# A change to a kernel

A Trainium2 kernel in raw Bass. Each change is traced through the code before it is run; then its result is given, and at the end why.

## The inputs

The reference program's inputs, by name, type and shape:

~~~text
x: float32 [8, 1024, 512]
cond_1024: float32 [8, 512]
L0_cond_base_layer: float32 [512, 512]
L0_cond_w1: float32 [512, 512]
L0_cond_b1: float32 [512]
L0_cond_w2: float32 [512, 8192]
L0_cond_b2: float32 [8192]
L0_cond_ln_g: float32 [512]
L0_cond_ln_b: float32 [512]
L1_cond_weight: float32 [512, 512]
~~~

## The kernel

This version passes the check below. Parts that the changes do not touch are left out, as marked.

~~~python
from contextlib import ExitStack
import concourse.bass as bass
from concourse import mybir
ALU = mybir.AluOpType
ACT = mybir.ActivationFunctionType
F32 = mybir.dt.float32
F32R = mybir.dt.float32r
P = 128
B = 8
T = 1024
D = 512
RANK = 8
KC = D // P
HALVES = 2
TH = T // HALVES
UNITS = 16
STORED = 5
BANKS = 4
RTMP = 2
LN_EPS = 1e-5
# ... lines 21 to 27 stand in the diff
    ctx = ExitStack()
    with ctx:
        def sb(name, shape, dt=F32):
            return ctx.enter_context(nc.sbuf_tensor(name, shape, dt))
        def sem(name):
# ... lines 33 to 45 stand in the diff
        ysb = sb("ysb", [P, KC, 64])
# ... lines 47 to 55 stand in the diff
        dts = sb("dts", [P, B, KC])
        dinv = sb("dinv", [P, B, KC])
        lns = sb("lns", [P, 16, KC * B])
        cond = cond_prm[:, 0:KC * B].rearrange("p (k b) -> p k b", k=KC)
        prm = cond_prm[:, KC * B:].rearrange("p (i k) -> p i k", i=3)
        wms, w1sq, w0raw = base[:, 2], base[:, 3], base[:, 4]
        ysq, ae = [base[:, 1, 2, i * P:(i + 1) * P].rearrange("p (k c) -> p k c", k=KC) for i in range(2)]
        d2_rows, h_rows = base[:, 1, 2, 2 * P:3 * P], base[:, 1, 2, 3 * P:4 * P]
        b2s = base[0:16, 1, 3, :]
# ... lines 65 to 79 stand in the diff
        w0n_loaded = sem("w0n_loaded")
# ... lines 81 to 87 stand in the diff
        mask_ready = sem("mask_ready")
        ys_ready = sem("ys_ready")
        w1sq_ready = sem("w1sq_ready")
# ... lines 91 to 104 left out
        first_fixed = sem("first_fixed")
# ... lines 106 to 113 left out
        r_used = sem("r_used")
# ... lines 115 to 117 left out
        r_lo = sem("r_lo")
        tile_done = sem("tile_done")
        bank_free = sem("bank_free")
# ... lines 121 to 134 left out
        ac_done = sem("ac_done")
        p_summed = sem("p_summed")
        p_hi = sem("p_hi")
# ... lines 138 to 148 stand in the diff
            if b == 0:
                return
            if b > STORED:
                engine.wait_ge(r_used, 3 * b)
            elif kc < KC - 1:
                engine.wait_ge(r_used, 3 * (b - 1) + kc + 1)
            else:
                engine.wait_ge(tile_done, b * KC)
        block = ctx.enter_context(nc.Block())
        @block.sync
        def _(sp):
            def load_w2(unit):
                at = unit % STREAMS
                if unit >= STREAMS:
# ... lines 163 to 174 stand in the diff
            sp.dma_start(w0raw[:, 1], w0T[:, 1]).then_inc(w0_loaded[1], 16)
            for kc in range(2, KC):
                sp.dma_start(w1s[:, kc], w1n[:, kc]).then_inc(w1_loaded[kc], 16)
            for kc in range(2, KC):
                sp.dma_start(w0raw[:, kc], w0T[:, kc]).then_inc(w0_loaded[kc], 16)
            sp.dma_start(wms, wm).then_inc(wm_loaded, 16)
            sp.dma_start(b2s, b2q).then_inc(b2_loaded, 16)
            for unit in range(UNITS):
# ... lines 183 to 216 stand in the diff
                for g in range(2):
                    for q in range(2):
                        src = ident[:, q * 64:(q + 1) * 64].rearrange("p (r b) -> p r b", b=B)[:, :, 4 * g:4 * g + 4]
                        dst = perm[:, 2 * c + g].rearrange("p (u v r b) -> p u v r b", u=2, v=2, b=4)
# ... lines 221 to 226 stand in the diff
                    pool.wait_ge(squared, 1)
                else:
                    pool.wait_ge(squared, 2)
                if b == 2:
# ... lines 231 to 236 stand in the diff
        def _(act):
            nc.scalar.dma_start(w0raw[:, 0], w0T[:, 0]).then_inc(w0_loaded[0], 16)
            act.wait_ge(pool_step, 1)
            nc.scalar.activation(lns[:, 15, 0:1], ones[:, 0:1], ACT.Sqrt)
            def w0_high(kc):
                act.wait_ge(w0_eyed, kc + 1)
                nc.scalar.copy(w0s[:, 0, kc], w0raw[:, kc]).then_inc(w0_hi, 1)
            def r_high(b, kc):
                act.wait_ge(r_eyed, b * KC + kc + 1)
                rs_free(act, b, kc)
                nc.scalar.copy(rs[:, kc, 0], rtmp[:, kc % RTMP]).then_inc(r_hi, 1)
            def evacuate_base(b, chunks=range(KC)):
                for cc in chunks:
                    act.wait_ge(tile_done, b * KC + cc + 1)
                    nc.scalar.copy(base[:, b, cc, :], tiles[cc][:]).then_inc(bank_free, 1)
# ... lines 252 to 272 left out
            nc.scalar.activation(lns[:, 15, 0:1], ones[:, 0:1], ACT.Gelu)
            act.wait_ge(h_done, 1)
            nc.scalar.copy(h_rows, aux[1][:, P:2 * P]).then_inc(h_copied, 1)
            r_high(1, 0)
            r_high(1, 1)
# ... lines 278 to 281 left out
            r_high(1, 2)
            r_high(1, 3)
            for b in (1, 2):
                for kc in range(KC - 1):
                    r_high(b + 1, kc)
                evacuate_base(b)
# ... lines 288 to 314 stand in the diff
            nc.scalar.copy(asp[64:128, :], ab[64:128, :]).then_inc(a_hi, 1)
            evacuate_base(3)
            r_high(4, 3)
            act.wait_ge(c_done, 1)
            nc.scalar.copy(c_part, aux[1][64:128, :]).then_inc(c_halved, 1)
            act.wait_ge(c_step, 1)
            nc.scalar.copy(csp[0:64, :], ct).then_inc(c_hi, 1)
            squared_rows(asq, 0, acc2, 1)
# ... lines 323 to 371 stand in the diff
            def step(instruction):
                small[0] += 1
                instruction.then_inc(ln_step, 1)
# ... lines 375 to 384 left out
            def turned(i):
                return aux[0][:, i * P:(i + 1) * P].rearrange("p (k c) -> p k c", k=KC)[:, :, 0:B]
# ... lines 387 to 415 left out
            def r_scale(b, kc):
                n = b * KC + kc
                slot = rtmp[:, kc % RTMP]
# ... lines 419 to 433 left out
            def r_build(b):
                r_scale(b, 0)
                r_scale(b, 1)
                r_low(b, 0)
                r_scale(b, 2)
                r_low(b, 1)
                r_scale(b, 3)
                r_low(b, 2)
                r_low(b, 3)
# ... lines 443 to 490 left out
            nc.vector.tensor_tensor(by_chunk(11), turned(2), prm[:, 0].to_broadcast([P, KC, B]),
                                    ALU.add).then_inc(z_ready, 1)
            dve.wait_ge(h_ready, 1)
            dve.wait_ge(consts_ready, 4)
            for u in range(4):
                nc.vector.tensor_tensor(hz[:, u], lns[:, 15].rearrange("p (k o b) -> p k o b", k=KC, o=1)
                                        .to_broadcast([P, KC, 4, B]),
                                        eye4[:, u].rearrange("p (o r c) -> p o r c", o=1, c=1)
                                        .to_broadcast([P, KC, 4, B]), ALU.mult).then_inc(hz_ready, 1)
            r_scale(1, 3)
            r_low(1, 2)
            r_low(1, 3)
# ... lines 503 to 509 stand in the diff
            r_scale(4, 0)
            r_scale(4, 1)
# ... lines 512 to 515 left out
            def fix_first(cc):
                dve.wait_ge(w0n_loaded, 16)
                blk = w0nat[:, cc, cc * P:(cc + 1) * P]
                nc.vector.scalar_tensor_tensor(blk, ident[:], 2.0, blk, ALU.mult, ALU.add).then_inc(first_fixed, 1)
                dve.wait_ge(first_fixed, 3 * cc + 1)
                dve.wait_ge(spread_done, 1)
                nc.vector.tensor_tensor(w0nat[:, cc], spare[:], w0nat[:, cc], ALU.mult).then_inc(first_fixed, 1)
# ... lines 523 to 533 stand in the diff
                                               by[:].rearrange("p b (k o) -> p k o b", o=1)
                                               .to_broadcast([P, KC, RANK, B]), ALU.mult)
            dve.wait_ge(acc2_steps, UNITS + 1)
            nc.vector.tensor_copy(ab, acc2[:]).then_inc(ab_ready, 1)
            r_low(4, 2)
            dve.wait_ge(a_hi, 2)
            nc.vector.tensor_tensor(asp[64:128, :], ab[64:128, :], asp[64:128, :].bitcast(F32),
                                    ALU.subtract).then_inc(a_lo, 1)
            dve.wait_ge(bt_done, 1)
            columns(ysb, ys).then_inc(cols_ready, 1)
            columns(dib, dinv).then_inc(cols_ready, 1)
            fix_first(0)
            r_low(4, 3)
            dve.wait_ge(c_halved, 1)
            nc.vector.tensor_tensor(ct, aux[1][0:64, :], c_part, ALU.add).then_inc(c_step, 1)
# ... lines 549 to 588 stand in the diff
            def warm_up(n):
                for _ in range(n):
                    nc.tensor.matmul(tiles[BANKS - 1][:, 0:P], ones[:], ones[:], start=True, stop=True)
            def narrow(at, small, wide, ready=None):
                for kc in range(KC):
                    if ready:
                        pe.wait_ge(ready, kc + 1)
                    for g in range(KC):
                        last = nc.tensor.matmul(aux[1][32 * g:32 * g + 32, at * P:(at + 1) * P], small[:, kc],
                                                wide[:, kc, g * P:(g + 1) * P], start=kc == 0, stop=kc == KC - 1,
                                                skip_group_check=True)
                return last
            warm_up(6)
            pe.wait_ge(ln_step, 1)
            nc.tensor.matmul(aux[0][:, 0:B], ones[:], lns[:, 14, 0:B], start=True, stop=True).then_inc(sum_done, 1)
# ... lines 604 to 609 left out
            def w2_unit():
# ... lines 611 to 614 left out
                for g in range(4):
                    last = nc.tensor.matmul(acc2[32 * g:32 * g + 32, :], hz[:, u // 4, u % 4], streams[u % STREAMS][:, g, :],
                                            start=False, stop=True, skip_group_check=True)
                last.then_inc(acc2_steps, 1)
            def first_base(between):
                for kc in range(KC):
                    for u, v in ((0, 0), (1, 0), (0, 1)):
# ... lines 622 to 628 left out
                        for cc in range(KC):
                            last = nc.tensor.matmul(tiles[cc][:], w0s[:, u, kc, cc * P:(cc + 1) * P], rs[:, kc, v],
# ... lines 631 to 634 left out
                        if kc < KC - 1 and v:
                            last.then_inc(r_used, 1)
                        between(kc, u, v)
            def base_tiles(b, between):
                for kc in range(KC):
                    pe.wait_ge(r_lo, b * KC + kc + 1)
                    for cc in range(KC):
                        if kc == 0:
                            pe.wait_ge(bank_free, b * KC + cc + 1 - BANKS)
                        cols = slice(cc * P, (cc + 1) * P)
                        for u, v in ((0, 0), (0, 1), (1, 0)):
                            last = nc.tensor.matmul(tiles[cc][:], w0s[:, u, kc, cols], rs[:, kc, v],
                                                    start=kc == 0 and (u, v) == (0, 0),
                                                    stop=kc == KC - 1 and (u, v) == (1, 0))
                        if kc == KC - 1:
                            last.then_inc(tile_done, 1)
# ... lines 651 to 676 stand in the diff
                if (kc, u, v) == (1, 0, 1):
                    pe.wait_ge(ysq_ready, 1)
                    narrow(0, ysq, w1sq, ready=w1sq_ready).then_inc(d2_done, 1)
                elif (kc, u, v) == (2, 0, 0):
                    pe.wait_ge(d2_copied, 1)
                    pe.wait_ge(consts_ready, 1)
                    nc.tensor.transpose(aux[0][:, P:2 * P], d2_rows, ident[:]).then_inc(d2_turned, 1)
                elif (kc, u, v) == (2, 0, 1):
# ... lines 685 to 687 left out
                elif (kc, u, v) == (3, 1, 0):
                    pe.wait_ge(h_copied, 1)
                    nc.tensor.transpose(aux[0][:, 2 * P:3 * P], h_rows, ident[:]).then_inc(h_turned, 1)
            def with_w2(b, kc):
# ... lines 692 to 698 stand in the diff
                    for c in range(KC):
                        last = nc.tensor.matmul(spare[:, c * P:(c + 1) * P], ones[:], d_spread[:, c], start=True,
                                                stop=True)
                    last.then_inc(spread_done, 1)
                for _ in range(W2_AFTER.get((b, kc), 0)):
                    w2_unit()
                if (b, kc) == (3, 3):
                    pe.wait_ge(ab_ready, 1)
                    for c in range(KC):
                        last = nc.tensor.transpose(aux[0][:, c * 64:(c + 1) * 64], ab[0:64, c * P:(c + 1) * P],
                                                   ident[0:64, 0:64])
                    last.then_inc(bt_done, 1)
# ... lines 711 to 713 left out
            def with_chain(kc):
                if kc == 0:
# ... lines 716 to 721 left out
                    for i in range(2):
                        for g in range(2):
                            c = 2 * g + i
                            last = nc.tensor.matmul(aux[1][64 * g:64 * g + 64, c * P:(c + 1) * P], dib[:, c],
# ... lines 726 to 730 left out
                elif kc == 1:
# ... lines 732 to 734 left out
                    permute(aux[0], 3, csp)
            for kc in range(KC):
                pe.wait_ge(r_lo, 4 * KC + kc + 1)
                if kc == KC - 1:
                    pe.wait_ge(squared, 4)
                for cc in range(KC):
                    if kc == 0:
                        pe.wait_ge(bank_free, 3 * KC + cc + 1)
                    cols = slice(cc * P, (cc + 1) * P)
                    for u, v in ((0, 0), (0, 1), (1, 0)):
                        last = nc.tensor.matmul(tiles[cc][:], w0s[:, u, kc, cols], rs[:, kc, v],
                                                start=kc == 0 and (u, v) == (0, 0), stop=False)
                    if kc == KC - 1:
                        rank_tile(0, cc, start=False).then_inc(tile_done, 1)
# ... lines 749 to 779 stand in the diff
    from concourse.bass_utils import run_bass_kernel_spmd
    def chunked(a):
# ... lines 782 to 785 left out
    x = a["x"].reshape(B, HALVES, TH, 2, 2, P)
    x = np.ascontiguousarray(x.transpose(0, 1, 3, 5, 4, 2))
    w2 = a["L0_cond_w2"].reshape(KC, P, 2, D, 2, 4)[:, :, ::-1]
    w2 = np.ascontiguousarray(w2.transpose(5, 0, 1, 2, 4, 3)).reshape(UNITS, P, 4, D)
    b2 = np.ascontiguousarray(a["L0_cond_b2"].reshape(2, D, RANK)[::-1].transpose(0, 2, 1)).reshape(16, D)
    arrays = {
        "xT": x,
# ... lines 793 to 807 left out
~~~

## The check

Each version is built for the chip and then run in the instruction-level simulator with its race detector on. The run must end, and the outputs must be finite and agree with the reference within bounds. A version can fail by a data race, a semaphore race, a deadlock, NaN or inf, wrong values, a read of memory that it has not written, or a refusal by the build. The simulator fills memory that was never written with NaN and refuses most reads of bytes that still belong to an earlier tile.

## Change 1, to the kernel above

~~~diff
--- before.py
+++ after.py
@@ -21,7 +21,19 @@
 D_EPS = 1e-8
 YS_SCALE = float(D) ** -0.5
 STREAMS = 5
-PAIRS = 8
+PAIRS = 4
+RAW = 6
+X_RING = 4
+Q_RING = 8
+FAST = (2, 4)
+STEPS = (("a11", "b11", 0, True), ("a12", "b21", 2, True), ("s2", "t2", 0, False), ("s3", "t3", 2, True),
+         ("s1", "t1", 0, False), ("s4", "b22", 0, False), ("a22", "t4", 2, False))
+X_STEP = {x: j for j, (_, x, _, _) in enumerate(STEPS)}
+Q_STEP = {q: j for j, (q, _, _, _) in enumerate(STEPS)}
+X_QUARTER = {"b11": (0, 0), "b21": (0, 1), "b12": (1, 0), "b22": (1, 1)}
+X_LAST = {(0, 0): "t1", (0, 1): "t4", (1, 0): "t3", (1, 1): "b22"}
+X_HOME = {"b11": (0, 0), "b21": (0, 1), "b22": (1, 1), "t1": (0, 0), "t3": (1, 0), "t4": (0, 1), "t2": "sum"}
+Q_HOME = {"a11": (0, 0), "a12": (0, 1), "a22": (1, 1), "s2": (0, 0), "s3": (1, 0), "s4": (0, 1), "s1": "sum"}
 ORDER = (1, 2, 3, 4, 0, 5, 6, 7)
 W2_AFTER = {(1, 0): 3, (1, 2): 3, (2, 0): 3, (2, 2): 3, (3, 0): 4}
 def cond_residual_kernel(nc, xT, condp, w0T, w0n, w1n, wm, w2u, b2q, out):
@@ -33,13 +45,13 @@
             return ctx.enter_context(nc.semaphore(name))
         base = sb("base", [P, STORED, KC, D])
         w0s = sb("w0s", [P, 2, KC, D], F32R)
-        qs = sb("qs", [P, 2, 2, KC, D], F32R)
+        qs = sb("qs", [P, Q_RING, 2, D], F32R)
         rs = sb("rs", [P, KC, 2, D], F32R)
         w1s = sb("w1s", [P, KC, D])
         rtmp = sb("rtmp", [P, RTMP, D])
         stream = sb("stream", [P, 4, KC, D])
         xr = sb("xr", [P, 2, 2, TH])
-        xs = sb("xs", [P, HALVES, 2, KC, TH], F32R)
+        xs = sb("xs", [P, X_RING, 2, 2, TH], F32R)
         asq = sb("asq", [P, 2, D], F32R)
         csq = sb("csq", [P, 2, D], F32R)
         amk = sb("amk", [P, 2, D], F32R)
@@ -47,9 +59,8 @@
         dib = sb("dib", [P, KC, 64])
         ones = sb("ones", [P, P])
         ident = sb("ident", [P, P])
-        sel2 = sb("sel2", [16, P])
         eye4 = sb("eye4", [P, 4, 4])
-        sel3 = sb("sel3", [P, 32, 4])
+        q_sum = sb("q_sum", [P, 2, 2 * P])
         mask = sb("mask", [P, 2, 4])
         cond_prm = sb("cond_prm", [P, KC * B + 3 * KC])
         ys = sb("ys", [P, B, KC])
@@ -65,15 +76,19 @@
         hz = base[:, 3, 0, :].rearrange("p (u k r b) -> p u k r b", u=4, k=KC, r=4)
         d_spread = base[:, 3, 3, :].rearrange("p (k n) -> p k n", k=KC)
         w0nat = base[:, 4]
-        asp, csp = qs[:, 1, 0, 0], qs[:, 1, 0, 1]
-        perm = qs[:, 1, 0, 2].rearrange("p (o m) -> p o m", o=4)
-        pairs = stream[:].rearrange("p s (q o) n -> p (s q) o n", q=2)
+        asp, csp = qs[:, 4, 0], qs[:, 4, 1]
+        perm = qs[:, 5, 0].rearrange("p (o m) -> p o m", o=4)
+        sel3 = ysb[:, 0:2].rearrange("p k (q b) -> p (k q) b", b=4)
+        sel2 = dib[0:16, 0:2].rearrange("p k c -> p (k c)")
+        pairs = stream[:, 0:2].rearrange("p s (q o) n -> p (s q) o n", q=2)
+        raw = [xr[:, 0], xr[:, 1], stream[:, 2, 0:2], stream[:, 2, 2:4], stream[:, 3, 0:2], stream[:, 3, 2:4]]
         streams = [stream[:, i] for i in range(4)] + [xr[:].rearrange("p c k n -> p (c k) n")]
         ab, ct, c_part = stream[:, 0, 0], stream[0:64, 0, 1], stream[0:64, 0, 2]
         tiles = [ctx.enter_context(nc.psum_tensor(f"tile{i}", [P, D], F32)) for i in range(BANKS)]
         acc2 = ctx.enter_context(nc.psum_tensor("acc2", [P, D], F32))
         spare = ctx.enter_context(nc.psum_tensor("spare", [P, D], F32))
         aux = [ctx.enter_context(nc.psum_tensor(f"aux{i}", [P, D], F32)) for i in range(2)]
+        ranks = [aux[0], aux[1], acc2, spare]
         cond_loaded = sem("cond_loaded")
         w1_loaded = [sem(f"w1_loaded{i}") for i in range(KC)]
         w0_loaded = [sem(f"w0_loaded{i}") for i in range(KC)]
@@ -81,7 +96,7 @@
         wm_loaded = sem("wm_loaded")
         b2_loaded = sem("b2_loaded")
         w2_loaded = [sem(f"w2_loaded{i}") for i in range(STREAMS)]
-        x_loaded = [sem(f"x_loaded{i}") for i in range(2)]
+        x_loaded = [sem(f"x_loaded{i}") for i in range(RAW)]
         stored = [sem(f"stored{i}") for i in range(PAIRS)]
         consts_ready = sem("consts_ready")
         pool_step = sem("pool_step")
@@ -138,11 +153,63 @@
         p_lo = sem("p_lo")
         x_hi = sem("x_hi")
         x_lo = sem("x_lo")
+        x_stepped = sem("x_stepped")
+        q_stepped = sem("q_stepped")
+        block_out = sem("block_out")
         EARLY = STORED * KC
-        def main_tile(b, h, o):
-            return EARLY + (b * HALVES + h) * KC + o
-        def x_unit(b, h, cp):
-            return (b * HALVES + h) * 2 + cp
+        x_op, q_op, tile_no, act_no, dve_no, raw_no, x_used, q_used, raw_used = {}, {}, {}, {}, {}, {}, [], [], []
+        loads, raw_loads = [0] * RAW, {}
+        n_tile, n_act, n_dve = EARLY, EARLY - KC, 0
+        for b in range(B):
+            if b in FAST:
+                for j, (q, x, _, _) in enumerate(STEPS):
+                    x_op[b, x], q_op[b, q] = len(x_used), len(q_used)
+                    x_used.append(n_tile + 2 * j + 2)
+                    q_used.append(n_tile + 2 * j + 2)
+                    for m in range(2):
+                        tile_no[b, j, m] = n_tile + 2 * j + m + 1
+                n_tile += 2 * len(STEPS)
+                for i, name in enumerate(("a", "b", "c", "c12")):
+                    for m in range(2):
+                        act_no[b, name, m] = n_act + 2 * i + m + 1
+                for i, name in enumerate(("c11", "c22", "c21")):
+                    for m in range(2):
+                        n_dve += 1
+                        dve_no[b, name, m] = n_dve
+            else:
+                for h in range(HALVES):
+                    for cp in range(2):
+                        x_op[b, (h, cp)] = len(x_used)
+                        x_used.append(n_tile + (h + 1) * KC)
+                    for o in range(KC):
+                        tile_no[b, h, o] = n_tile + h * KC + o + 1
+                        act_no[b, h, o] = n_act + h * KC + o + 1
+                for cc in range(KC):
+                    q_op[b, cc] = len(q_used)
+                    q_used.append(n_tile + HALVES * KC)
+                n_tile += HALVES * KC
+            n_act += HALVES * KC
+            for h in range(HALVES):
+                for cp in range(2):
+                    r = len(raw_used)
+                    raw_no[b, (h, cp)] = r
+                    loads[r % RAW] += 1
+                    raw_loads[b, (h, cp)] = loads[r % RAW]
+                    raw_used.append(x_op[b, X_LAST[h, cp] if b in FAST else (h, cp)] + 1)
+            if b in FAST:
+                raw_no[b, "sum"] = len(raw_used)
+                raw_used.append(x_op[b, "t2"] + 1)
+        def x_raw(b, home):
+            return raw[raw_no[b, home] % RAW]
+        def x_slot(b, x):
+            return xs[:, x_op[b, x] % X_RING]
+        def q_slot(b, q):
+            return qs[:, q_op[b, q] % Q_RING]
+        def q_raw(b, home):
+            if home == "sum":
+                return q_sum[:]
+            i, j = home
+            return base[:, b - 1, 2 * j:2 * j + 2, 2 * P * i:2 * P * i + 2 * P]
         def keep(b, cc):
             return (b - 1) * KC + cc + 1
         def rs_free(engine, b, kc):
@@ -163,12 +230,12 @@
                     sp.wait_ge(acc2_steps, 1 + unit - STREAMS + 1)
                 sp.dma_start(streams[at], w2u[unit]).then_inc(w2_loaded[at], 16)
             def load_x(b, h, cp):
-                n = x_unit(b, h, cp)
-                if n >= 2:
-                    sp.wait_ge(x_lo, n - 1)
+                r = raw_no[b, (h, cp)]
+                if r >= RAW:
+                    sp.wait_ge(x_lo, raw_used[r - RAW])
                 else:
                     sp.wait_ge(acc2_steps, 1 + UNITS - 1)
-                sp.dma_start(xr[:, cp], xT[b, h, cp]).then_inc(x_loaded[cp], 16)
+                sp.dma_start(raw[r % RAW], xT[b, h, cp]).then_inc(x_loaded[r % RAW], 16)
             sp.dma_start(cond_prm[:], condp).then_inc(cond_loaded, 16)
             sp.dma_start(w1s[:, 0], w1n[:, 0]).then_inc(w1_loaded[0], 16)
             sp.dma_start(w1s[:, 1], w1n[:, 1]).then_inc(w1_loaded[1], 16)
@@ -183,34 +250,29 @@
                 load_w2(unit)
             sp.wait_ge(w0_lo, KC)
             sp.dma_start(w0nat, w0n).then_inc(w0n_loaded, 16)
-            for cp in range(2):
-                load_x(0, 0, cp)
-            for cp in range(2):
-                load_x(0, 1, cp)
             for b in range(B):
                 for h in range(HALVES):
-                    if b + 1 < B:
-                        for cp in range(2):
-                            load_x(b + 1, h, cp)
+                    for cp in range(2):
+                        load_x(b, h, cp)
             for i in range(PAIRS):
-                sp.wait_ge(stored[i], 16 * (B * KC // PAIRS + (i == PAIRS - 1)))
+                sp.wait_ge(stored[i], 16 * (B + (i == PAIRS - 1)))
         @block.gpsimd
         def _(pool):
             nc.gpsimd.memset(ones[:], 1.0).then_inc(pool_step, 1)
             nc.gpsimd.memset(base[:, 1, 2, 0:2 * P], 0.0).then_inc(pool_step, 1)
-            nc.gpsimd.memset(sel3[:], 0.0).then_inc(pool_step, 1)
+            nc.gpsimd.memset(sel3, 0.0).then_inc(pool_step, 1)
             nc.gpsimd.memset(eye4[:], 0.0).then_inc(pool_step, 1)
             pool.wait_ge(pool_step, 4)
             nc.gpsimd.affine_select(out=ident[:], in_=ones[:], compare_op=ALU.is_equal, fill=0.0, base=0,
                                     pattern=[[-1, P]], channel_multiplier=1).then_inc(consts_ready, 1)
-            nc.gpsimd.affine_select(out=sel3[:], in_=sel3[:], compare_op=ALU.not_equal, fill=1.0, base=0,
+            nc.gpsimd.affine_select(out=sel3, in_=sel3, compare_op=ALU.not_equal, fill=1.0, base=0,
                                     pattern=[[-4, 32], [-1, 4]], channel_multiplier=1).then_inc(consts_ready, 1)
             nc.gpsimd.affine_select(out=eye4[:], in_=eye4[:], compare_op=ALU.not_equal, fill=1.0, base=0,
                                     pattern=[[-1, 4], [1, 4]], channel_multiplier=0).then_inc(consts_ready, 1)
-            nc.gpsimd.affine_select(out=sel2[:], in_=ones[0:16, :], compare_op=ALU.is_ge, fill=0.0, base=0,
+            nc.gpsimd.affine_select(out=sel2, in_=ones[0:16, :], compare_op=ALU.is_ge, fill=0.0, base=0,
                                     pattern=[[1, P]], channel_multiplier=-8).then_inc(pool_step, 1)
             pool.wait_ge(pool_step, 5)
-            nc.gpsimd.affine_select(out=sel2[:], in_=sel2[:], compare_op=ALU.is_ge, fill=0.0, base=7,
+            nc.gpsimd.affine_select(out=sel2, in_=sel2, compare_op=ALU.is_ge, fill=0.0, base=7,
                                     pattern=[[-1, P]], channel_multiplier=8).then_inc(consts_ready, 1)
             pool.wait_ge(consts_ready, 4)
             for c in range(2):
@@ -221,6 +283,11 @@
                         for i in range(2):
                             at = dst[:, q, i] if c else dst[:, i, q]
                             nc.gpsimd.tensor_copy(at, src).then_inc(perm_ready, 1)
+            def store_blocks(b):
+                for slot, name in ((0, "c11"), (2, "c22"), (1, "c21")):
+                    h, oh = int(name[2]) - 1, int(name[1]) - 1
+                    pool.wait_ge(block_out, dve_no[b, name, 1])
+                    nc.gpsimd.dma_start(out[b, h, oh], pairs[:, slot]).then_inc(stored[slot], 16)
             pool.wait_ge(mask_ready, 1)
             for b in range(B):
                 if b < 4:
@@ -231,6 +298,8 @@
                     pool.wait_ge(tile_done, EARLY)
                 elif b > 2:
                     pool.wait_ge(ac_done, keep(b - 2, KC - 1))
+                if b - 1 in FAST:
+                    store_blocks(b - 1)
                 nc.gpsimd.tensor_scalar(amk[:, b % 2], asq[:, b // 4].bitcast(F32), mask[:, 0, b % 4:b % 4 + 1], None,
                                         ALU.mult).then_inc(amk_ready, 1)
         @block.scalar
@@ -288,27 +357,40 @@
                 r_high(b + 1, KC - 1)
             for kc in range(KC - 1):
                 r_high(4, kc)
-            def x_high(b, h, cp):
-                act.wait_ge(x_loaded[cp], 16 * (b * HALVES + h + 1))
-                if b > 0:
-                    act.wait_ge(tile_done, main_tile(b - 1, h, KC - 1) + 1)
-                nc.scalar.copy(xs[:, h, 0, 2 * cp:2 * cp + 2, :], xr[:, cp]).then_inc(x_hi, 1)
+            def x_high(b, x):
+                home = X_HOME[x] if b in FAST else x
+                if b in FAST and x[0] == "t":
+                    act.wait_ge(x_stepped, 4 * FAST.index(b) + {"t1": 1, "t3": 2, "t2": 3, "t4": 4}[x])
+                else:
+                    act.wait_ge(x_loaded[raw_no[b, home] % RAW], 16 * raw_loads[b, home])
+                if x_op[b, x] >= X_RING:
+                    act.wait_ge(tile_done, x_used[x_op[b, x] - X_RING])
+                nc.scalar.copy(x_slot(b, x)[:, 0], x_raw(b, home)).then_inc(x_hi, 1)
             def squared_rows(to, g, bank, n):
                 act.wait_ge(perm_done, n)
                 nc.scalar.copy(to[:, g], bank[:]).then_inc(squared, 1)
-            def q_high(b, cc):
+            def q_high(b, q):
                 if b == 0:
-                    act.wait_ge(tile_done, EARLY - KC + cc + 1)
-                    src = tiles[cc][:]
+                    act.wait_ge(tile_done, EARLY - KC + q + 1)
+                    src = tiles[q][:]
+                elif b in FAST:
+                    if Q_HOME[q] == "sum" or q[0] == "s":
+                        act.wait_ge(q_stepped, 4 * FAST.index(b) + {"s1": 1, "s3": 2, "s2": 3, "s4": 4}[q])
+                    else:
+                        act.wait_ge(p_summed, keep(b, KC - 1))
+                    src = q_raw(b, Q_HOME[q])
                 elif b < STORED:
-                    act.wait_ge(p_summed, keep(b, cc))
-                    src = base[:, b - 1, cc, :]
+                    act.wait_ge(p_summed, keep(b, q))
+                    src = base[:, b - 1, q, :]
                 else:
-                    act.wait_ge(ac_done, keep(b, cc))
-                    src = aux[cc % 2][:]
-                if b >= 2:
-                    act.wait_ge(tile_done, main_tile(b - 2, 1, KC - 1) + 1)
-                nc.scalar.copy(qs[:, b % 2, 0, cc], src).then_inc(p_hi, 1)
+                    act.wait_ge(ac_done, keep(b, q))
+                    src = ranks[q][:]
+                if q_op[b, q] >= Q_RING:
+                    act.wait_ge(tile_done, q_used[q_op[b, q] - Q_RING])
+                to = q_slot(b, q)[:, 0]
+                if b in FAST:
+                    to = to.rearrange("p (k n) -> p k n", k=2)
+                nc.scalar.copy(to, src).then_inc(p_hi, 1)
             act.wait_ge(ab_ready, 1)
             act.wait_ge(perm_ready, 16)
             nc.scalar.copy(asp[0:64, :], ab[64:128, :]).then_inc(a_hi, 1)
@@ -323,49 +405,99 @@
             squared_rows(asq, 1, aux[0], 2)
             squared_rows(csq, 0, acc2, 3)
             squared_rows(csq, 1, aux[0], 4)
-            x_high(0, 0, 0)
-            x_high(0, 0, 1)
+            x_high(0, (0, 0))
+            x_high(0, (0, 1))
             for cc in range(KC):
                 q_high(0, cc)
             def evacuate_out(b, h, o):
-                n = main_tile(b, h, o)
-                m = (b * HALVES + h) * 2 + o // 2
-                act.wait_ge(tile_done, n + 1)
-                if o % 2 == 0 and m >= PAIRS:
-                    act.wait_ge(stored[m % PAIRS], 16 * (m // PAIRS))
-                nc.scalar.activation(pairs[:, m % PAIRS, o % 2], tiles[n % BANKS][:], ACT.Copy,
+                slot = 2 * h + o // 2
+                act.wait_ge(tile_done, tile_no[b, h, o])
+                if o % 2 == 0 and b > 0:
+                    act.wait_ge(stored[slot], 16 * b)
+                nc.scalar.activation(pairs[:, slot, o % 2], tiles[o][:], ACT.Copy,
                                      scale=dts[:, b, o:o + 1]).then_inc(bank_free, 1)
-                alone = m == B * KC - 1
+                alone = (b, slot) == (B - 1, PAIRS - 1)
                 if o % 2 == 1 or alone:
                     part = slice(o % 2, o % 2 + 1) if alone else slice(0, 2)
-                    act.wait_ge(bank_free, n + 1 - KC)
-                    nc.scalar.dma_start(out[b, h, o // 2, :, part],
-                                        pairs[:, m % PAIRS, part]).then_inc(stored[m % PAIRS], 16)
+                    act.wait_ge(bank_free, act_no[b, h, o])
+                    nc.scalar.dma_start(out[b, h, o // 2, :, part], pairs[:, slot, part]).then_inc(stored[slot], 16)
+            def evacuate_block(b, name, j, slot, oh):
+                for m in range(2):
+                    act.wait_ge(tile_done, tile_no[b, j, m])
+                    if m == 0:
+                        act.wait_ge(stored[slot], 16 * b)
+                    o = 2 * oh + m
+                    nc.scalar.activation(pairs[:, slot, m], tiles[m][:], ACT.Copy,
+                                         scale=dts[:, b, o:o + 1]).then_inc(bank_free, 1)
+            def plain_batch(b):
+                n = b + 1
+                x_high(b, (1, 0))
+                evacuate_out(b, 0, 0)
+                x_high(b, (1, 1))
+                evacuate_out(b, 0, 1)
+                if STORED < n < B:
+                    for kc in range(KC):
+                        r_high(n, kc)
+                evacuate_out(b, 0, 2)
+                evacuate_out(b, 0, 3)
+                if n in FAST:
+                    q_high(n, "a11")
+                    q_high(n, "a12")
+                    x_high(n, "b11")
+                    evacuate_out(b, 1, 0)
+                    x_high(n, "b21")
+                    evacuate_out(b, 1, 1)
+                    q_high(n, "s2")
+                    q_high(n, "s3")
+                elif n < B:
+                    if n >= STORED:
+                        for cc in range(KC):
+                            q_high(n, cc)
+                    for cp in range(2):
+                        x_high(n, (0, cp))
+                        if n < STORED:
+                            q_high(n, 2 * cp)
+                            q_high(n, 2 * cp + 1)
+                        evacuate_out(b, 1, cp)
+                else:
+                    evacuate_out(b, 1, 0)
+                    evacuate_out(b, 1, 1)
+                if b == 0:
+                    r_high(STORED, 0)
+                evacuate_out(b, 1, 2)
+                if b == 0:
+                    r_high(STORED, 1)
+                evacuate_out(b, 1, 3)
+                if b == 0:
+                    r_high(STORED, 2)
+                    r_high(STORED, 3)
+            def fast_batch(b):
+                n = b + 1
+                x_high(b, "t2")
+                q_high(b, "s1")
+                evacuate_block(b, "a", 0, 0, 0)
+                x_high(b, "t3")
+                q_high(b, "s4")
+                x_high(b, "t1")
+                q_high(b, "a22")
+                evacuate_block(b, "b", 2, 1, 1)
+                x_high(b, "b22")
+                x_high(b, "t4")
+                q_high(n, 0)
+                q_high(n, 1)
+                evacuate_block(b, "c", 4, 2, 1)
+                x_high(n, (0, 0))
+                q_high(n, 2)
+                q_high(n, 3)
+                x_high(n, (0, 1))
+                evacuate_block(b, "c12", 5, 3, 0)
+                act.wait_ge(bank_free, act_no[b, "c12", 1])
+                nc.scalar.dma_start(out[b, 1, 0], pairs[:, 3]).then_inc(stored[3], 16)
             for b in range(B):
-                late = STORED <= b + 1 < B
-                for cp in range(2):
-                    x_high(b, 1, cp)
-                    if not late:
-                        evacuate_out(b, 0, cp)
-                if late:
-                    for cp in range(2):
-                        evacuate_out(b, 0, cp)
-                        r_high(b + 1, 2 * cp)
-                        r_high(b + 1, 2 * cp + 1)
-                for o in (2, 3):
-                    evacuate_out(b, 0, o)
-                if late:
-                    for cc in range(KC):
-                        q_high(b + 1, cc)
-                for cp in range(2):
-                    if b + 1 < B:
-                        x_high(b + 1, 0, cp)
-                    if b + 1 < STORED:
-                        q_high(b + 1, 2 * cp)
-                        q_high(b + 1, 2 * cp + 1)
-                    evacuate_out(b, 1, cp)
-                for o in (2, 3):
-                    evacuate_out(b, 1, o)
+                if b in FAST:
+                    fast_batch(b)
+                else:
+                    plain_batch(b)
         @block.vector
         def _(dve):
             small = [0]
@@ -503,7 +635,7 @@
             for kc in range(KC):
                 nc.vector.tensor_scalar(d_spread[:, kc], ident[:], dinv[:, ORDER[0], kc:kc + 1], None,
                                         ALU.mult).then_inc(spread_ready, 1)
-            nc.vector.tensor_reduce(mask[:, 0], sel3[:].rearrange("p q b -> p b q"), mybir.AxisListType.X,
+            nc.vector.tensor_reduce(mask[:, 0], sel3.rearrange("p q b -> p b q"), mybir.AxisListType.X,
                                     ALU.add).then_inc(mask_ready, 1)
             r_build(2)
             r_build(3)
@@ -523,11 +655,22 @@
                 dve.wait_ge(first_fixed, 3 * cc + 2)
                 dve.wait_ge(bank_free, cc + 1)
                 nc.vector.tensor_tensor(base[:, 0, cc], base[:, 0, cc], w0nat[:, cc], ALU.add).then_inc(first_fixed, 1)
-            def x_low(b, h, cp):
-                dve.wait_ge(x_hi, x_unit(b, h, cp) + 1)
-                nc.vector.tensor_tensor(xs[:, h, 1, 2 * cp:2 * cp + 2, :], xr[:, cp],
-                                        xs[:, h, 0, 2 * cp:2 * cp + 2, :].bitcast(F32),
+            def x_low(b, x):
+                home = X_HOME[x] if b in FAST else x
+                dve.wait_ge(x_hi, x_op[b, x] + 1)
+                nc.vector.tensor_tensor(x_slot(b, x)[:, 1], x_raw(b, home), x_slot(b, x)[:, 0].bitcast(F32),
                                         ALU.subtract).then_inc(x_lo, 1)
+            def x_sums(b):
+                n = 4 * FAST.index(b)
+                b11, b21, b12, b22, t2 = [x_raw(b, k) for k in ((0, 0), (0, 1), (1, 0), (1, 1), "sum")]
+                dve.wait_ge(x_loaded[raw_no[b, (1, 0)] % RAW], 16 * raw_loads[b, (1, 0)])
+                nc.vector.tensor_tensor(b11, b12, b11, ALU.subtract).then_inc(x_stepped, 1)
+                dve.wait_ge(x_loaded[raw_no[b, (1, 1)] % RAW], 16 * raw_loads[b, (1, 1)])
+                nc.vector.tensor_tensor(b12, b22, b12, ALU.subtract).then_inc(x_stepped, 1)
+                dve.wait_ge(x_stepped, n + 1)
+                nc.vector.tensor_tensor(t2, b22, b11, ALU.subtract).then_inc(x_stepped, 1)
+                dve.wait_ge(x_stepped, n + 3)
+                nc.vector.tensor_tensor(b21, b21, t2, ALU.subtract).then_inc(x_stepped, 1)
             def columns(to, by):
                 return nc.vector.tensor_tensor(to[:].rearrange("p k (r b) -> p k r b", b=B),
                                                aux[0][:, 0:KC * 64].rearrange("p (k r b) -> p k r b", k=KC, b=B),
@@ -549,40 +692,102 @@
             dve.wait_ge(c_hi, 1)
             nc.vector.tensor_tensor(csp[64:128, :], ct, csp[0:64, :].bitcast(F32), ALU.subtract).then_inc(c_lo, 1)
             fix_first(1)
-            x_low(0, 0, 0)
-            x_low(0, 0, 1)
+            x_low(0, (0, 0))
+            x_low(0, (0, 1))
             def p_sum(b, cc):
                 if b == ORDER[0]:
-                    if cc >= 2:
-                        fix_first(cc)
                     dve.wait_ge(first_fixed, 3 * cc + 3)
                 dve.wait_ge(ac_done, keep(b, cc))
                 dve.wait_ge(bank_free, keep(b, cc))
-                nc.vector.tensor_tensor(base[:, b - 1, cc, :], aux[cc % 2][:], base[:, b - 1, cc, :],
+                nc.vector.tensor_tensor(base[:, b - 1, cc, :], ranks[cc][:], base[:, b - 1, cc, :],
                                         ALU.add).then_inc(p_summed, 1)
-            def q_low(b, cc):
-                dve.wait_ge(p_hi, b * KC + cc + 1)
-                src = tiles[cc][:] if b == 0 else base[:, b - 1, cc, :] if b < STORED else aux[cc % 2][:]
-                nc.vector.tensor_tensor(qs[:, b % 2, 1, cc], src, qs[:, b % 2, 0, cc].bitcast(F32),
-                                        ALU.subtract).then_inc(p_lo, 1)
+            def q_low(b, q):
+                dve.wait_ge(p_hi, q_op[b, q] + 1)
+                to, hi = q_slot(b, q)[:, 1], q_slot(b, q)[:, 0].bitcast(F32)
+                if b in FAST:
+                    src = q_raw(b, Q_HOME[q])
+                    to, hi = [a.rearrange("p (k n) -> p k n", k=2) for a in (to, hi)]
+                else:
+                    src = tiles[q][:] if b == 0 else base[:, b - 1, q, :] if b < STORED else ranks[q][:]
+                nc.vector.tensor_tensor(to, src, hi, ALU.subtract).then_inc(p_lo, 1)
+            def fast_operands(b):
+                n = 4 * FAST.index(b)
+                a11, a12, a21, a22 = [q_raw(b, k) for k in ((0, 0), (0, 1), (1, 0), (1, 1))]
+                dve.wait_ge(p_summed, keep(b, KC - 1))
+                nc.vector.tensor_tensor(q_sum[:], a21, a22, ALU.add).then_inc(q_stepped, 1)
+                nc.vector.tensor_tensor(a21, a11, a21, ALU.subtract).then_inc(q_stepped, 1)
+                q_low(b, "a11")
+                q_low(b, "a12")
+                dve.wait_ge(q_stepped, n + 1)
+                nc.vector.tensor_tensor(a11, q_sum[:], a11, ALU.subtract).then_inc(q_stepped, 1)
+                dve.wait_ge(q_stepped, n + 3)
+                nc.vector.tensor_tensor(a12, a12, a11, ALU.subtract).then_inc(q_stepped, 1)
+                x_low(b, "b11")
+                x_low(b, "b21")
+                x_sums(b)
+                q_low(b, "s2")
+                q_low(b, "s3")
+            def finish_block(b, name, j, part, slot, oh):
+                for m in range(2):
+                    dve.wait_ge(tile_done, tile_no[b, j, m])
+                    dve.wait_ge(bank_free, act_no[b, part, m])
+                    to = pairs[:, slot, m]
+                    o = 2 * oh + m
+                    nc.vector.scalar_tensor_tensor(to, tiles[2 + m][:], dts[:, b, o:o + 1], to, ALU.mult,
+                                                   ALU.add).then_inc(block_out, 1)
             for cc in range(KC):
                 q_low(0, cc)
+            def plain_batch(b):
+                n = b + 1
+                x_low(b, (1, 0))
+                x_low(b, (1, 1))
+                if b == 0:
+                    fix_first(2)
+                    fix_first(3)
+                if STORED < n < B:
+                    r_build(n)
+                    for cc in range(KC):
+                        q_low(n, cc)
+                elif n < STORED:
+                    for cc in range(KC):
+                        p_sum(n, cc)
+                if n in FAST:
+                    fast_operands(n)
+                    if n + 1 < STORED:
+                        for cc in range(KC):
+                            p_sum(n + 1, cc)
+                elif n < B:
+                    for cp in range(2):
+                        x_low(n, (0, cp))
+                        if n < STORED:
+                            q_low(n, 2 * cp)
+                            q_low(n, 2 * cp + 1)
+                if b == 0:
+                    r_build(STORED)
+            def fast_batch(b):
+                n = b + 1
+                x_low(b, "t2")
+                q_low(b, "s1")
+                finish_block(b, "c11", 1, "a", 0, 0)
+                x_low(b, "t3")
+                q_low(b, "s4")
+                x_low(b, "t1")
+                q_low(b, "a22")
+                x_low(b, "b22")
+                x_low(b, "t4")
+                q_low(n, 0)
+                q_low(n, 1)
+                finish_block(b, "c22", 3, "c", 2, 1)
+                x_low(n, (0, 0))
+                q_low(n, 2)
+                q_low(n, 3)
+                x_low(n, (0, 1))
+                finish_block(b, "c21", 6, "b", 1, 1)
             for b in range(B):
-                for cp in range(2):
-                    x_low(b, 1, cp)
-                if b + 1 < STORED:
-                    for cc in range(KC):
-                        p_sum(b + 1, cc)
-                elif b + 1 < B:
-                    r_build(b + 1)
-                    for cc in range(KC):
-                        q_low(b + 1, cc)
-                if b + 1 < B:
-                    for cp in range(2):
-                        x_low(b + 1, 0, cp)
-                        if b + 1 < STORED:
-                            q_low(b + 1, 2 * cp)
-                            q_low(b + 1, 2 * cp + 1)
+                if b in FAST:
+                    fast_batch(b)
+                else:
+                    plain_batch(b)
         @block.tensor
         def _(pe):
             pe.wait_ge(pool_step, 1)
@@ -651,26 +856,32 @@
                         elif cc == KC - 1:
                             last.then_inc(r_used, 1)
                     between(b, kc)
-            def aux_free(b, cc):
-                n = keep(b, cc) - 1
-                if n >= 2:
-                    pe.wait_ge(*((p_summed, n - 1) if n - 2 < keep(STORED, 0) - 1 else (p_lo, KC + n - 1)))
+            def rank_free(b, cc):
+                if b > STORED:
+                    pe.wait_ge(p_lo, q_op[b - 1, cc] + 1)
+                elif b > 1:
+                    pe.wait_ge(p_summed, keep(b - 1, cc))
+                elif cc == KC - 1:
+                    pe.wait_ge(first_fixed, 3 * KC)
             def rank_tile(b, cc, start=True):
                 pe.wait_ge(amk_ready, b + 1)
-                return nc.tensor.matmul((aux[cc % 2] if b else tiles[cc])[:], amk[:, b % 2, cc * P:(cc + 1) * P],
+                return nc.tensor.matmul((ranks[cc] if b else tiles[cc])[:], amk[:, b % 2, cc * P:(cc + 1) * P],
                                         csq[:, b // 4], start=start, stop=True)
-            def late_base(b):
-                pe.wait_ge(r_lo, b * KC + KC)
-                for cc in range(KC):
-                    aux_free(b, cc)
-                    cols = slice(cc * P, (cc + 1) * P)
-                    for kc in range(KC):
-                        for u, v in ((0, 0), (0, 1), (1, 0)):
-                            last = nc.tensor.matmul(aux[cc % 2][:], w0s[:, u, kc, cols], rs[:, kc, v],
-                                                    start=kc == 0 and (u, v) == (0, 0), stop=False)
-                    if cc == KC - 1:
-                        last.then_inc(r_used, 3)
-                    rank_tile(b, cc, start=False).then_inc(ac_done, 1)
+            def rank(b, cc):
+                rank_free(b, cc)
+                rank_tile(b, cc).then_inc(ac_done, 1)
+            def late_base(b, cc):
+                if cc == 0:
+                    pe.wait_ge(r_lo, b * KC + KC)
+                rank_free(b, cc)
+                cols = slice(cc * P, (cc + 1) * P)
+                for kc in range(KC):
+                    for u, v in ((0, 0), (0, 1), (1, 0)):
+                        last = nc.tensor.matmul(ranks[cc][:], w0s[:, u, kc, cols], rs[:, kc, v],
+                                                start=kc == 0 and (u, v) == (0, 0), stop=False)
+                if cc == KC - 1:
+                    last.then_inc(r_used, 3)
+                rank_tile(b, cc, start=False).then_inc(ac_done, 1)
             def permute(bank, which, rows):
                 nc.tensor.matmul(bank[:], perm[:, which], rows, start=True, stop=True).then_inc(perm_done, 1)
             def early(kc, u, v):
@@ -692,7 +903,7 @@
                 if (b, kc) == (1, 0):
                     pe.wait_ge(b2_loaded, 16)
                     pe.wait_ge(consts_ready, 4)
-                    nc.tensor.matmul(acc2[:], sel2[:], b2s, start=True, stop=True,
+                    nc.tensor.matmul(acc2[:], sel2, b2s, start=True, stop=True,
                                      skip_group_check=True).then_inc(acc2_steps, 1)
                 elif (b, kc) == (1, 1):
                     pe.wait_ge(spread_ready, KC)
@@ -749,31 +960,70 @@
                     elif cc == KC - 1:
                         last.then_inc(r_used, 1)
                 with_chain(kc)
-            for b in range(B):
-                if b > 0:
-                    pe.wait_ge(p_lo, b * KC + KC)
+            def bank_ready(b, j, m):
+                at = j + m
+                if b == 0:
+                    pe.wait_ge(p_lo, at + 1)
+                elif b - 1 in FAST:
+                    pe.wait_ge(*((bank_free, act_no[b - 1, "c12", at]) if at < 2
+                                 else (block_out, dve_no[b - 1, "c21", at - 2])))
+                else:
+                    pe.wait_ge(bank_free, act_no[b - 1, 1, at])
+            def plain_batch(b):
+                n = b + 1
                 for h in range(HALVES):
-                    pe.wait_ge(x_lo, x_unit(b, h, 1) + 1)
                     for o in range(KC):
-                        n = main_tile(b, h, o)
-                        if n >= EARLY + BANKS:
-                            pe.wait_ge(bank_free, n + 1 - 2 * BANKS)
+                        if h == 0:
+                            bank_ready(b, o, 0)
                         else:
-                            pe.wait_ge(p_lo, o + 1)
+                            pe.wait_ge(bank_free, act_no[b, 0, o])
                         cols = slice(o * P, (o + 1) * P)
                         for cc in range(KC):
-                            if n == EARLY:
-                                pe.wait_ge(p_lo, cc + 1)
+                            if o == 0:
+                                pe.wait_ge(x_lo, x_op[b, (h, cc // 2)] + 1)
+                                if h == 0:
+                                    pe.wait_ge(p_lo, q_op[b, cc] + 1)
                             for u, v in ((0, 0), (0, 1), (1, 0)):
-                                last = nc.tensor.matmul(tiles[n % BANKS][:], qs[:, b % 2, u, cc, cols],
-                                                        xs[:, h, v, cc], start=cc == 0 and (u, v) == (0, 0),
+                                last = nc.tensor.matmul(tiles[o][:], q_slot(b, cc)[:, u, cols],
+                                                        x_slot(b, (h, cc // 2))[:, v, cc % 2],
+                                                        start=cc == 0 and (u, v) == (0, 0),
                                                         stop=cc == KC - 1 and (u, v) == (1, 0))
                         last.then_inc(tile_done, 1)
-                        if h == 0 and b + 1 < STORED:
-                            aux_free(b + 1, o)
-                            rank_tile(b + 1, o).then_inc(ac_done, 1)
-                    if h == 0 and STORED <= b + 1 < B:
-                        late_base(b + 1)
+                        if h == 0 and n < STORED:
+                            rank(n, o)
+                        elif h == 1 and n in FAST and n + 1 < STORED:
+                            rank(n + 1, o)
+                    if h == 0 and STORED <= n < B:
+                        for cc in range(KC):
+                            late_base(n, cc)
+            given = {2: "a", 3: "c11", 4: "b", 5: "c", 6: "c22"}
+            def fast_batch(b):
+                n = b + 1
+                for j, (q, x, bank, opens) in enumerate(STEPS):
+                    pe.wait_ge(x_lo, x_op[b, x] + 1)
+                    pe.wait_ge(p_lo, q_op[b, q] + 1)
+                    for m in range(2):
+                        if j < 2:
+                            bank_ready(b, bank, m)
+                        elif bank == 0:
+                            pe.wait_ge(bank_free, act_no[b, given[j], m])
+                        else:
+                            pe.wait_ge(block_out, dve_no[b, given[j], m])
+                        for k in range(2):
+                            cols = slice(k * 2 * P + m * P, k * 2 * P + (m + 1) * P)
+                            for u, v in ((0, 0), (0, 1), (1, 0)):
+                                last = nc.tensor.matmul(tiles[bank + m][:], q_slot(b, q)[:, u, cols],
+                                                        x_slot(b, x)[:, v, k],
+                                                        start=opens and k == 0 and (u, v) == (0, 0),
+                                                        stop=k == 1 and (u, v) == (1, 0), skip_group_check=True)
+                        last.then_inc(tile_done, 1)
+                    if n >= STORED and 1 <= j <= 4:
+                        late_base(n, j - 1)
+            for b in range(B):
+                if b in FAST:
+                    fast_batch(b)
+                else:
+                    plain_batch(b)
 def kernel(**inputs):
     import numpy as np
     import concourse.bacc as bacc
~~~

### Trace

**Step 1. Hunks in order.**
- Constants: PAIRS 8→4; RAW, X_RING, Q_RING, FAST=(2,4), and the STEPS tables are new.
- Buffers: `qs` becomes 8 slots of [2,512] and `xs` 4 slots of [2,2,512]. `sel2`/`sel3` move into `dib`/`ysb`. `q_sum` is added. `asp`, `csp`, `perm` move to qs slots 4 and 5. `pairs` is now stream 0:2, `raw` is six slots in `xr` and stream 2:4, and `ranks` is aux0, aux1, acc2, spare.
- Semaphores: six `x_loaded`, four `stored`, and new `x_stepped`, `q_stepped`, `block_out`. Count tables are built in Python.
- SP: `load_x` by raw ring. Pool: sel aliases and `store_blocks` before `amk`.
- ACT, DVE, PE: plain and fast batches. `rank_free`, `rank` and `late_base` are rewritten.

**Step 2. Space.** Bytes per partition:
- base 40960, w0s 16384, qs 32768, rs 16384, w1s 8192, rtmp 4096, stream 32768, xr 8192, xs 32768: 192512.
- asq, csq, amk 12288: 204800.
- ysb, dib 2048 and ones, ident 1024: 207872.
- eye4 64, q_sum 2048, mask 32, cond_prm 176, ys/dts/dinv 384, lns 2048: 212688.

The Trainium skill's SBUF page gives 224−16, about 208 KiB. This fits with 304 bytes to spare. PSUM has 4+1+1+2 = 8 banks, unchanged.

**Step 3. Aliased constants.** Does `columns(ysb, ys)` destroy `sel3` early? The printed reader is the `mask` reduce, earlier on the same DVE queue, and `columns` also waits `bt_done`. The PE reads `sel2` at (1,0), and `bt_done` comes from PE transposes at (3,3). `asp`, `csp` and `perm` in slots 4 and 5 are first overwritten by `q_high(1, 0)`. ACT gets there only after `squared_rows(csq, 1, aux[0], 4)` waited `perm_done` 4. No conflict in printed lines.

**Step 4. Raw ring.** Raw numbers: b0 0–3, b1 4–7, b2 8–11 plus sum 12, b3 13–16, b4 17–20 plus sum 21. First loads wait `acc2_steps` 16, so unit 14 is done. Streams 2, 3 and 4 last held units 12, 13 and 14, and unit 15 sits in stream 0, which is not raw. T2 for b2 goes to slot 0, last held by r=6 = (1,(1,0)), whose `x_low` precedes `x_sums` on DVE, where T2 first waits `x_stepped` n + 1. Load r=18 waits `x_lo` for t2. Load r=14 waits `x_lo` for t1 of batch 2. All ordered.

**Step 5. Operand rings.** X ops: b0 0–3, b1 4–7, b2 8–14. t2 is op 10 and needs op 6, which ends with batch 1. Q ops: b1 4–7, b2 8–14, b3 15–18. s1 is op 12 and needs op 4, also the end of batch 1. (3,3) is op 18 and needs op 10, step 2. ACT and DVE issue in the same order as the numbering, so the `x_hi`, `x_lo`, `p_hi` and `p_lo` counts match.

**Step 6. Algebra.** The sums are S1=A21+A22, S3=A11−A21, S2=S1−A11, S4=A12−S2, T1=B12−B11, T3=B22−B12, T2=B22−T1, T4=B21−T2. Banks 0/1 hold P1, then +S2T2, +S1T1, +S4B22, which ends at C12. Banks 2/3 hold A12B21 (C11 with "a"), then S3T3 (C22 with "c"), then +A22T4 (C21 with "b"). The values are right. `given`, with `bank_ready` for the first two products, makes each PE write wait for the preceding read of that bank. Accumulating with no new start continues on set bits, as the PSUM page states.

**Step 7. Rank banks at batch 0.** PE runs `rank(1, o)`. Is `spare` still being read? `rank_free(1, 3)` waits `first_fixed` 12. DVE reaches `fix_first(2)` and `fix_first(3)` after `x_low(0,(1,1))`, which needs no rank result. acc2's last reader is `squared` 3, and PE waited `squared` 4. This closes.

**Step 8. PE in batch 1.** n = 2. At h=0 the test `n < STORED` gives `rank(2, o)`. At h=1, `n in FAST and n + 1 < STORED` is 3 < 5, so `rank(3, o)` follows each of the h=1 tiles. `rank_tile(3)` has `pe.wait_ge(amk_ready, b + 1)`, that is 4. Who gives the fourth increment?

**Step 9. Pool loop by hand.**
- b=0 and b=1: `squared` 1, then amk; `amk_ready` reaches 2.
- b=2: `tile_done` 20. `b - 1 in FAST` tests 1, false. amk; `amk_ready` = 3.
- b=3: `ac_done` ≥ keep(1,3) = 4, met in batch 0. `b - 1 in FAST` tests 2, which is true. `store_blocks(2)` is placed before the `tensor_scalar` that gives `amk_ready` 4. Its first line is `pool.wait_ge(block_out, dve_no[b, name, 1])` with c11, value 2.

`block_out` is raised only in `finish_block`, on DVE in `fast_batch(2)`. Its first call waits `tile_done` for `tile_no[2, 1, 0]`, a matmul of batch 2, step 1. In PE program order that follows `rank(3, 0)` of batch 1.

**Step 10. Is there a way around?** PE stops at `rank_tile(3, 0)`, after batch 1's first h=1 tile, holding out for `amk_ready` 4. Pool holds out for `block_out` 2. `block_out` needs a batch 2 tile from PE. DVE is stuck even earlier: after `p_sum(2)` and `fast_operands(2)`, `p_sum(3, 0)` waits `ac_done` keep(3,0) = 9, while `ac_done` stays at 8. ACT stops at `evacuate_out(1, 1, 1)`, whose tile never comes. `amk_ready` has one increment per Pool trip in the printed lines, and the left-out lines lie before the main batches on other engines. A surplus increment there would break the `b + 1` count that guards every `amk` read. The cycle PE → Pool → DVE → PE stands on every schedule.

**Step 11. Remaining place.** For batch 4 the same pattern is harmless. `store_blocks(4)` stands before amk(5), and `late_base(5)` runs after step 1 of `fast_batch(4)`. Yet `store_blocks(4)` also waits c22 and c21, and c21 comes after step 6. `late_base(5, 0)` at j=1 waits `amk_ready` 6, ahead of step 6. So it is not harmless: a second cycle of the same kind waits there, never reached.

**Step 12. Weighing.** No earlier race, bad read or illegal operand showed up in the printed code, and batch 0 appears to run through. The first fault met is the circular wait in the middle of batch 1, certain and independent of timing. Forecast: the run stalls with PE on `amk_ready` 4 and Pool on `block_out` 2.

Verdict before the run: it deadlocks (chance of passing: 3 in 100).

### Result

The version deadlocked.

~~~text
DeadlockException: Deadlock detected!
simulate(): machine quiescent with 34 timeline(s) still parked — deadlock:
  core 0 I-1169: parked on SemWait { wait: SyncWait { sync_type: semaphore, id: 178, ant_name: Some("p_hi"), wait_mode: sem_ge_imm, wait_value: Some(11), wait_reg: None }, receive_overhead_ns: 7 }
  core 0 I-118: parked on SemWait { wait: SyncWait { sync_type: semaphore, id: 181, ant_name: Some("x_lo"), wait_mode: sem_ge_imm, wait_value: Some(13), wait_reg: None }, receive_overhead_ns: 0 }
  core 0 I-204: parked on SemWait { wait: SyncWait { sync_type: semaphore, id: 184, ant_name: Some("block_out"), wait_mode: sem_ge_imm, wait_value: Some(2), wait_reg: None }, receive_overhead_ns: 8 }
  core 0 I-2105: parked on SemWait { wait: SyncWait { sync_type: semaphore, id: 168, ant_name: Some("amk_ready"), wait_mode: sem_ge_imm, wait_value: Some(4), wait_reg: None }, receive_overhead_ns: 29 }
[cut]
~~~

## Trying a fix

Step 9 found it: `amk_ready` 4 is PE's wait in `rank_tile(3, 0)`, `block_out` 2 Pool's in `store_blocks(2)`. DVE's `p_hi` 11 is `q_low(2, "s2")`, earlier than step 10 says; SP's `x_lo` 13 follows. The stores must come after `amk`, which also cures step 11's cycle.

~~~diff
--- before.py
+++ after.py
@@ -299,8 +299,8 @@
                 elif b > 2:
                     pool.wait_ge(ac_done, keep(b - 2, KC - 1))
+                nc.gpsimd.tensor_scalar(amk[:, b % 2], asq[:, b // 4].bitcast(F32), mask[:, 0, b % 4:b % 4 + 1], None,
+                                        ALU.mult).then_inc(amk_ready, 1)
                 if b - 1 in FAST:
                     store_blocks(b - 1)
-                nc.gpsimd.tensor_scalar(amk[:, b % 2], asq[:, b // 4].bitcast(F32), mask[:, 0, b % 4:b % 4 + 1], None,
-                                        ALU.mult).then_inc(amk_ready, 1)
         @block.scalar
         def _(act):
~~~

`amk_ready` 4 then needs only `ac_done` 4, and `amk_ready` 6 only `ac_done` 12, both met in time. The next `amk` after each store is read one batch later, so Pool's wait closes no cycle. Counts and space stay as they were. Batches 2 to 7 now run for the first time; a hidden race or a numerical bound is the remaining risk, though their ring counts agree by hand. Chance of passing: 82 in 100.

The patched version stopped with an error in the simulator.

~~~text
RuntimeError: Attempt to update semaphore #123 stored0 in software dma but it must start at 0 and instead its value is 32
~~~

### A second try, on top of the first

The first fault is gone: Pool now reaches `store_blocks(2)`, and a second fault that it hid shows. The message names `stored0` at 32, used by a software DMA that needs it at 0. Batches 0 and 1 are plain, so `evacuate_out` on ACT has raised `stored[0]` by 16 each. The change's line `nc.gpsimd.dma_start(out[b, h, oh], pairs[:, slot]).then_inc(stored[slot], 16)` then issues the first Pool store on it. The Trainium skill's DMA page asks for a dedicated semaphore that is 0 at first DMA use. Slots 1 and 2 have the same slip. Pool therefore needs three semaphores of its own, and each wait for a slot must count both kinds: before batch b, one Pool store per earlier fast batch and the rest from ACT. Slot 3 is ACT's alone. Moving the stores to SP would put them between loads that block.

~~~diff
--- before.py
+++ after.py
@@ -157,4 +157,10 @@
         q_stepped = sem("q_stepped")
         block_out = sem("block_out")
+        block_stored = [sem(f"block_stored{i}") for i in range(PAIRS - 1)]
+        def slot_free(engine, slot, b):
+            fast = sum(f < b for f in FAST) if slot < PAIRS - 1 else 0
+            engine.wait_ge(stored[slot], 16 * (b - fast))
+            if fast:
+                engine.wait_ge(block_stored[slot], 16 * fast)
         EARLY = STORED * KC
         x_op, q_op, tile_no, act_no, dve_no, raw_no, x_used, q_used, raw_used = {}, {}, {}, {}, {}, {}, [], [], []
@@ -255,6 +261,7 @@
                     for cp in range(2):
                         load_x(b, h, cp)
-            for i in range(PAIRS):
-                sp.wait_ge(stored[i], 16 * (B + (i == PAIRS - 1)))
+            for i in range(PAIRS - 1):
+                slot_free(sp, i, B)
+            sp.wait_ge(stored[PAIRS - 1], 16 * (B + 1))
         @block.gpsimd
         def _(pool):
@@ -288,5 +295,5 @@
                     h, oh = int(name[2]) - 1, int(name[1]) - 1
                     pool.wait_ge(block_out, dve_no[b, name, 1])
-                    nc.gpsimd.dma_start(out[b, h, oh], pairs[:, slot]).then_inc(stored[slot], 16)
+                    nc.gpsimd.dma_start(out[b, h, oh], pairs[:, slot]).then_inc(block_stored[slot], 16)
             pool.wait_ge(mask_ready, 1)
             for b in range(B):
@@ -414,5 +421,5 @@
                 act.wait_ge(tile_done, tile_no[b, h, o])
                 if o % 2 == 0 and b > 0:
-                    act.wait_ge(stored[slot], 16 * b)
+                    slot_free(act, slot, b)
                 nc.scalar.activation(pairs[:, slot, o % 2], tiles[o][:], ACT.Copy,
                                      scale=dts[:, b, o:o + 1]).then_inc(bank_free, 1)
@@ -426,5 +433,5 @@
                     act.wait_ge(tile_done, tile_no[b, j, m])
                     if m == 0:
-                        act.wait_ge(stored[slot], 16 * b)
+                        slot_free(act, slot, b)
                     o = 2 * oh + m
                     nc.scalar.activation(pairs[:, slot, m], tiles[m][:], ACT.Copy,
~~~

Each `block_stored` semaphore is raised by Pool alone and starts at 0, so the refusal goes. Slots 0 to 2 end at 16 * 6 on `stored` and 16 * 2 on `block_stored`; slot 3 keeps 16 * 9. Three more semaphores are few beside the highest id printed, 184, and the 256 on the core, of which some are reserved. The rest of batch 2, batches 3 to 7 and the numerical bounds have still not been seen to hold, which is the main risk. Chance of passing: 82 in 100.

The patched version passed the check.

The pass confirms both repairs together; the patched version was not run on a chip. The patch cures both faults, adds no needless order and gives up no overlap.

Corrections:
- "must come after `amk`": another queue would also do.
- "`amk_ready` 6 only `ac_done` 12": Pool's queue also puts `store_blocks(2)` first, up to `block_out` 6.
- "now reaches `store_blocks(2)`": it was parked there already; now it passes the c11 wait.

## Why change 1 failed

The deciding rule comes from the code: a wait blocks everything later on its queue. Before the change Pool issued no output stores, and its printed loop waited only on counts that earlier work supplies, so nothing stood ahead of `amk` that needed it.

The waits are ordinary semaphore waits, and the Trainium skill's page "Debugging Trainium Hangs" names unsatisfiable waits as a cause, so a chip would hang too (not run).

The second fault has its own rule: a semaphore used by a Pool DMA has to be 0 at its first use there, so it cannot continue a count that ACT's stores began. Before the change ACT issued all output stores, which kept each `stored` count with one engine.

The trace in hindsight. Steps 8 to 10 decided it; the first message bears out their two waits.

False steps:
- Step 2: "212688" and "304 bytes to spare"; the listed items sum to 212624, leaving about 200.
- Step 3: "first overwritten by `q_high(1, 0)`" holds for `asp` alone; `csp`, the second half of slot 4, is overwritten by `q_low(1, 0)` on DVE, and `perm`, in slot 5, by `q_high(1, 1)`.
- Step 10: DVE stuck "after `p_sum(2)` and `fast_operands(2)`" at `p_sum(3, 0)`; it is parked inside `fast_operands(2)`.
- Step 11: "the same pattern is harmless", reversed within the step.

Step 11's second cycle follows from the code (not run); the patched version lacks it, since `amk` for batch 5 now precedes `store_blocks(4)`. No step saw that ACT and Pool shared the `stored` semaphores. Steps 3 and 10 leaned partly on left-out lines. The result settles step 10's doubt about a surplus `amk_ready` increment.

To carry over. When a new wait is put into a queue that also produces an operand, list for each trip what the wait needs and check that nothing on the way to it, on any engine, waits for an increment issued behind that wait. When DMAs move to Pool's queue, give them semaphores that are 0 at their first use there.
